# A change to a kernel

A Trainium2 kernel in Tile for eight cores. Each change is traced through the code before it is run; then its result is given, and at the end why.

## The inputs

From the reference program:

~~~python
kernel_name = 'mk_cond_resid_d1_seqx_r2_e96b3f'
_drawn_inputs = setup_float32
def setup_float32(seed: int=0):
    np.random.seed(seed)
    _w = jnp.asarray
    def _rec_inputs():
        import jax
        import jax.numpy as jnp
        _rk = jax.random.key(0)
        x = -0.0003929 + 0.9999 * jax.random.normal(jax.random.fold_in(_rk, 1), (128, 128, 512), jnp.float32)
        _lenS = 128 - jax.random.randint(jax.random.fold_in(_rk, 7), (128,), 0, max(1, 128 // 4) + 1, jnp.int32)
        _lenS2 = 128 - jax.random.randint(jax.random.fold_in(_rk, 8), (128,), 0, max(1, 128 // 4) + 1, jnp.int32)
        cond_2048 = 0.00782532 + 1.00527 * jax.random.normal(jax.random.fold_in(_rk, 11), (128, 1024), jnp.float32)
        return (x, cond_2048)
    x, cond_2048 = _rec_inputs()
    def _L0_cond_setup():
        import jax, jax.numpy as jnp
        import numpy as np
        B, S, D_MODEL, D_INNER, D_STATE = (4, 2048, 512, 1024, 16)
        key = jax.random.key(0)
        ks = jax.random.split(key, 12)
        inp = {'x': jax.random.normal(ks[0], (B, S, D_MODEL), jnp.float32), 't_emb': jax.random.normal(ks[1], (B, D_INNER), jnp.float32), 'W_in': jax.random.normal(ks[2], (2 * D_INNER, D_MODEL), jnp.float32) * 0.02, 'W_conv': jax.random.normal(ks[3], (D_INNER, 1, 4), jnp.float32) * 0.1, 'b_conv': jnp.zeros((D_INNER,), jnp.float32), 'ln_g': jnp.ones((D_INNER,), jnp.float32), 'ln_b': jnp.zeros((D_INNER,), jnp.float32), 'W_xproj': jax.random.normal(ks[4], (3 * D_STATE, D_INNER), jnp.float32) * 0.02, 'W_dt': jax.random.normal(ks[5], (D_STATE, D_STATE), jnp.float32) * 0.01, 'b_dt': jax.random.uniform(ks[6], (D_STATE,), jnp.float32) * 0.1, 'A_log': jax.random.normal(ks[7], (D_STATE,), jnp.float32) * 0.1, 'D': jnp.ones((D_INNER,), jnp.float32) * 0.1, 'W_out': jax.random.normal(ks[8], (D_MODEL, D_INNER), jnp.float32) * 0.02}
        return inp
    _L0_cond_all = _L0_cond_setup()
    _L0_cond_in = {k: v for k, v in _L0_cond_all.items() if k in ('W_in', 'W_conv', 'b_conv', 'ln_g', 'ln_b', 'W_xproj', 'W_dt', 'b_dt', 'A_log', 'D', 'W_out')}
    del _L0_cond_all
    return {'x': x, 'cond_2048': cond_2048, 'L0_cond_W_in': _L0_cond_in['W_in'], 'L0_cond_W_conv': _L0_cond_in['W_conv'], 'L0_cond_b_conv': _L0_cond_in['b_conv'], 'L0_cond_ln_g': _L0_cond_in['ln_g'], 'L0_cond_ln_b': _L0_cond_in['ln_b'], 'L0_cond_W_xproj': _L0_cond_in['W_xproj'], 'L0_cond_W_dt': _L0_cond_in['W_dt'], 'L0_cond_b_dt': _L0_cond_in['b_dt'], 'L0_cond_A_log': _L0_cond_in['A_log'], 'L0_cond_D': _L0_cond_in['D'], 'L0_cond_W_out': _L0_cond_in['W_out']}
def setup_float32(seed=0):
    import zlib
    import numpy as np
    out = dict(_drawn_inputs(seed))
    spreads = {'L0_cond_b_conv': (0.0, 0.1),
     'L0_cond_ln_g': (1.0, 0.2),
     'L0_cond_ln_b': (0.0, 0.1),
     'L0_cond_D': (0.10000000149011612, 0.6)}
    factors = {'L0_cond_W_dt': 34.564, 'L0_cond_b_dt': 27.367, 'L0_cond_A_log': 8.0}
    for name, (base, spread) in spreads.items():
        noise = np.random.default_rng([zlib.crc32(name.encode()), seed]).standard_normal(out[name].shape)
        drawn = base * np.exp(spread * noise) if base else spread * noise
        out[name] = jnp.asarray(drawn.astype(out[name].dtype))
    for name, factor in factors.items():
        out[name] = (out[name] * factor).astype(out[name].dtype)
    return out
def setup_inputs():
    return {k: jnp.asarray(v).astype(jnp.bfloat16) for k, v in setup_float32(0).items()}
~~~

## The kernel

This version passes the check below.

~~~python
from contextlib import ExitStack
import ml_dtypes
import numpy as np
import concourse.bass as bass
from concourse import mybir
from concourse.dve_ops import TENSOR_ADD_SAT
F32 = mybir.dt.float32
F16 = mybir.dt.float16
BF16 = mybir.dt.bfloat16
ACT = mybir.ActivationFunctionType
ALU = mybir.AluOpType
NB = 16
S = 128
DM = 512
DI = 1024
TB = 16
NK = S // TB
PREFIX = "L0_cond_"
def input_shard_spec():
    eight = ("core_a", "core_b", "hbm")
    return {"x": (eight, None, None), "cond_2048": (eight, None)}
def _constants():
    p = np.arange(128)
    j, tq, b = p // 32, (p // 8) % 4, p % 8
    t = tq * 4 + j
    dp = np.zeros((128, 4, 128), np.float16)
    for s in range(4):
        dp[(p + 32 * s) % 128, s, p] = 1
    pi = np.zeros((128, 128), np.float32)
    pi[p, t * 8 + b] = 1
    m48 = np.zeros((128, 48), np.float32)
    m48[:32, :32] = np.eye(32)
    rep = np.zeros((128, 128), np.float32)
    rep[p[:16], :] = (np.arange(128)[None, :] % 16 == np.arange(16)[:, None])
    first = [("idb", np.eye(128)), ("piT", pi.T)]
    half = [
        ("dp", dp.reshape(128, 512)),
        ("mtok", b[:, None] == np.arange(8)),
        ("rt", t[:, None] == np.arange(16)),
        ("mbd", (p // 16)[:, None] == np.arange(8)),
        ("mt4", tq[:, None] == np.arange(4)),
    ]
    brain = [
        ("pi", pi),
        ("m48", m48),
        ("rep", rep),
    ]
    return first, half, brain
def kernel(tc, ins, outs):
    nc = tc.nc
    ctx = ExitStack()
    with ctx:
        _body(ctx, tc, nc, ins, outs)
def _body(ctx, tc, nc, ins, outs):
    x, cond = ins["x"], ins["cond_2048"]
    W = {k[len(PREFIX):]: v for k, v in ins.items() if k.startswith(PREFIX)}
    out = outs[0]
    cst = ctx.enter_context(tc.sbuf_pool(name="cst", bufs=1))
    wrk = ctx.enter_context(tc.sbuf_pool(name="wrk", bufs=2))
    hp = ctx.enter_context(tc.sbuf_pool(name="hp", bufs=36))
    pu = ctx.enter_context(tc.psum_pool(name="pu", bufs=3))
    pb = ctx.enter_context(tc.psum_pool(name="pb", bufs=2))
    C = {}
    parts3 = _constants()
    def load_const(i, nm, dt, npdt, eng):
        arr = np.concatenate([np.asarray(v, np.float32) for _, v in parts3[i]], axis=1).astype(npdt)
        t_ = cst.tile(list(arr.shape), dt, name="k_" + nm)
        eng.dma_start(out=t_[:], in_=nc.inline_tensor(arr, name="c_" + nm)[:])
        o = 0
        for n, v in parts3[i]:
            C[n] = t_[:, o:o + v.shape[1]]
            o += v.shape[1]
    early = [True]
    flip = [0]
    def bank(dtype=F32):
        n = 512 if dtype == F32 else 1024
        if early[0]:
            flip[0] += 1
            if flip[0] % 5 > 1:
                return pu.tile([128, 2 * n], dtype, name="u", tag="u")[:, 0:n]
        return pb.tile([128, n], dtype, name="bank", tag="bank")[:, :]
    WT = []
    def fetch_win(r):
        wt = hp.tile([128, 2, DM], BF16, name="wt", tag="h")
        nc.sync.dma_start(out=wt[:], in_=W["W_in"][r * 128:(r + 2) * 128, :].rearrange("(a p) d -> p a d", p=128))
        WT.append((r, wt))
    ones = cst.tile([128, 128], F16, name="ones")
    nc.vector.memset(ones[:], 1.0)
    gb = cst.tile([128, DI], BF16, name="gb")
    nc.vector.memset(gb[:], 0.0)
    half = cst.tile([128, 2], F32, name="half")
    nc.vector.memset(half[:], 0.5)
    warm = cst.tile([128, 2], F32, name="warm")
    load_const(0, "ci", BF16, ml_dtypes.bfloat16, nc.sync)
    idb = C["idb"]
    wcr = cst.tile([8, 512], BF16, name="wcr")
    nc.scalar.dma_start(out=wcr[:], in_=W["W_conv"][:, :, :].rearrange("(o p) a q -> o (p a q)", p=128))
    load_const(1, "ch", F16, np.float16, nc.gpsimd)
    dp = C["dp"].rearrange("p (s n) -> p s n", s=4)
    fetch_win(0)
    xs = [wrk.tile([128, 2, DM], BF16, name="x", tag="x", bufs=4)]
    xq = x[:, :, :].rearrange("(g b) t d -> b t g d", g=2)
    for b, eng in enumerate((nc.scalar, nc.gpsimd, nc.sync, nc.scalar, nc.gpsimd, nc.sync, nc.scalar, nc.gpsimd)):
        eng.dma_start(out=xs[0][b::8, :, :], in_=xq[b, 0:TB])
    fetch_win(2)
    cnd = hp.tile([16, DI], BF16, name="cnd", tag="h")
    nc.gpsimd.dma_start(out=cnd[:], in_=cond[:, :])
    vrow = cst.tile([24, 128], BF16, name="vrow")
    for i, n in enumerate(("ln_g", "ln_b", "b_conv")):
        nc.scalar.dma_start(out=vrow[8 * i:8 * i + 8, :], in_=W[n][:].rearrange("(o p) -> o p", p=128))
    nc.scalar.activation(warm[:], half[:], ACT.Silu)
    fetch_win(4)
    fetch_win(6)
    load_const(2, "cb", BF16, ml_dtypes.bfloat16, nc.sync)
    wx = hp.tile([48, DI], BF16, name="wx", tag="h")
    nc.sync.dma_start(out=wx[:], in_=W["W_xproj"][:, :])
    nc.sync.dma_start(out=C["m48"][32:48, 32:48], in_=W["W_dt"][:, :].rearrange("a b -> b a"), allow_slow_non_contiguous=True)
    small = cst.tile([16, 2], BF16, name="small")
    nc.sync.dma_start(out=small[:, 0:1], in_=W["b_dt"][:].unsqueeze(1), allow_slow_non_contiguous=True)
    nc.sync.dma_start(out=small[:, 1:2], in_=W["A_log"][:].unsqueeze(1), allow_slow_non_contiguous=True)
    nc.gpsimd.dma_start(out=gb[16:17, :], in_=W["ln_g"][:].unsqueeze(0))
    nc.gpsimd.dma_start(out=gb[17:18, :], in_=W["ln_b"][:].unsqueeze(0))
    winT = cst.tile([128, 4, 2 * DI], BF16, name="winT")
    woutT = cst.tile([128, 8, DM], BF16, name="woutT")
    dbc = cst.tile([128, DI], BF16, name="dbc")
    nc.gpsimd.dma_start(out=dbc[:], in_=W["D"][:].partition_broadcast(128))
    xdr = [nc.dram_tensor(f"xrel{k}", [2, 128, DM], BF16) for k in range(NK)]
    def relay_x(k):
        if k < NK:
            for g in range(2):
                nc.sync.dma_start(out=xdr[k][g].rearrange("(t b) d -> b t d", b=8), in_=x[g * 8:g * 8 + 8, k * TB:(k + 1) * TB, :])
    def load_x(k):
        t_ = wrk.tile([128, 2, DM], BF16, name="x", tag="x", bufs=4)
        nc.sync.dma_start(out=t_[:], in_=xdr[k][:, :, :].rearrange("g p d -> p g d"))
        xs.append(t_)
    relay_x(1)
    wp = cst.tile([128, 8, 49], F16, name="wp")
    nc.vector.memset(wp[:], 1.0)
    zero16 = cst.tile([128, 16], F32, name="zero16")
    nc.vector.memset(zero16[:], 0.0)
    xr = cst.tile([128, 8, 2, 19, 8], F16, name="xr")
    nc.gpsimd.memset(xr[:, :, :, 0:3, :].rearrange("p c g t b -> p (c g) (t b)"), 0.0)
    NW = 2
    WYs, MSs = [], []
    for i in range(NW):
        ms = cst.tile([128, 2, 128], F16, name=f"ms{i}")
        nc.gpsimd.memset(ms[:], 0.0)
        MSs.append(ms)
        wy = cst.tile([128, 2, 16, 32], F16, name=f"wy{i}")
        nc.gpsimd.memset(wy[:], 0.0)
        WYs.append(wy)
    hzero = hp.tile([128, DI], F16, name="h", tag="h")
    nc.gpsimd.memset(hzero[:], 0.0)
    cvec = cst.tile([128, 56], F32, name="cvec")
    lng, lnb, bcv = cvec[:, 0:8], cvec[:, 8:16], cvec[:, 16:24]
    teT = cst.tile([128, 8, 2, 8], F32, name="teT")
    diagw = cst.tile([128, 8, 4, 128], F16, name="diagw")
    dg = cst.tile([128, 8, 128], F16, name="dg")
    mt4 = cst.tile([128, 4], F32, name="mt4")
    wraw = cst.tile([128, 8, 48], F16, name="wraw")
    srow = cst.tile([128, 2, 48], F32, name="srow")
    bda = cst.tile([128, 2], F32, name="bda")
    bB = hp.tile([128, 8, 128], F16, name="bB", tag="h")
    def turn_win():
        r, wt = WT.pop(0)
        pt = bank(BF16)
        for a in range(2):
            for kd in range(4):
                nc.tensor.transpose(pt[:, (kd * 2 + a) * 128:(kd * 2 + a + 1) * 128], wt[:, a, kd * 128:(kd + 1) * 128], idb)
        if early[0] and r % 4:
            nc.vector.tensor_copy(out=winT[:, :, r * 128:(r + 2) * 128], in_=pt.rearrange("p (k c) -> p k c", k=4))
        else:
            nc.scalar.copy(out=winT[:, :, r * 128:(r + 2) * 128], in_=pt.rearrange("p (k c) -> p k c", k=4))
    def warm_up():
        ps = bank()
        for _ in range(9):
            nc.tensor.matmul(ps, lhsT=ones[:], rhs=gb[:, 0:512], start=True, stop=True)
    def taps():
        pt = bank(BF16)
        for q in range(4):
            nc.tensor.transpose(pt[:, 8 * q:8 * q + 8], wcr[:].rearrange("o (p q) -> o q p", q=4)[:, q, :], idb[0:8, 0:8])
        nc.vector.tensor_copy(out=cvec[:, 24:56], in_=pt[:, 0:32])
    def diagonals(c):
        for q in range(4):
            nc.vector.tensor_scalar(out=diagw[:, c, q, :], in0=dp[:, 0, :], scalar1=cvec[:, 24 + q * 8 + c:25 + q * 8 + c], scalar2=None, op0=ALU.mult)
    def embedding():
        pt = bank(BF16)
        for c in range(8):
            nc.tensor.transpose(pt[:, 16 * c:16 * c + 16], cnd[:, c * 128:(c + 1) * 128], idb[0:16, 0:16])
        nc.vector.tensor_copy(out=teT[:].rearrange("p c g b -> p (c g b)"), in_=pt[:, 0:128])
    def vectors():
        pt = bank(BF16)
        nc.tensor.transpose(pt[:, 0:24], vrow[:], idb[0:24, 0:24])
        nc.vector.tensor_copy(out=cvec[:, 0:24], in_=pt[:, 0:24])
        nc.vector.tensor_copy(out=mt4[:], in_=C["mt4"])
        nc.gpsimd.tensor_copy(out=bB[:], in_=lnb.unsqueeze(2).to_broadcast([128, 8, 128]))
        for c in range(8):
            nc.gpsimd.tensor_tensor(out=dg[:, c, :], in0=dp[:, 0, :], in1=lng[:, c:c + 1].to_broadcast([128, 128]), op=ALU.mult)
    def project_weights():
        wps = bank()
        for c in range(8):
            nc.tensor.matmul(wps[:, c * 48:(c + 1) * 48], lhsT=wx[:, c * 128:(c + 1) * 128], rhs=C["m48"][0:48, :], start=True, stop=True)
        nc.vector.tensor_copy(out=wraw[:], in_=wps[:, 0:384].rearrange("p (c m) -> p c m", c=8))
        nc.vector.tensor_tensor(out=wp[:, :, 0:48], in0=wraw[:], in1=lng.unsqueeze(2).to_broadcast([128, 8, 48]), op=ALU.mult)
    def more_weights():
        srp = bank()
        for c in range(8):
            nc.tensor.matmul(srp[:, 0:48], lhsT=ones[:], rhs=wp[:, c, 0:48], start=(c == 0), stop=(c == 7))
        for c in range(8):
            nc.tensor.matmul(srp[:, 64:112], lhsT=bB[:, c, :], rhs=wraw[:, c, :], start=(c == 0), stop=(c == 7))
        nc.vector.tensor_copy(out=srow[:], in_=srp[:, 0:128].rearrange("p (a m) -> p a m", a=2)[:, :, 0:48])
        bap = bank()
        nc.tensor.matmul(bap[:, 0:2], lhsT=C["rep"][0:16, :], rhs=small[:], start=True, stop=True)
        nc.vector.tensor_copy(out=bda[:, 0:1], in_=bap[:, 0:1])
        nc.scalar.activation(bda[:, 1:2], bap[:, 1:2], ACT.Tanh)
        nc.vector.tensor_scalar(out=bda[:, 1:2], in0=bda[:, 1:2], scalar1=-0.01, scalar2=None, op0=ALU.mult)
    def late_weights():
        for r in range(8, 16, 2):
            fetch_win(r)
        wts = []
        for r in range(4):
            wt = hp.tile([128, DI], BF16, name="wt", tag="h")
            nc.sync.dma_start(out=wt[:], in_=W["W_out"][r * 128:(r + 1) * 128, :])
            wts.append(wt)
        for _ in range(4):
            turn_win()
            yield 0.6, 0.95, 0
        for r in range(4):
            pt = bank(BF16)
            for c in range(8):
                nc.tensor.transpose(pt[:, c * 128:(c + 1) * 128], wts[r][:, c * 128:(c + 1) * 128], idb)
            nc.scalar.copy(out=woutT[:, :, r * 128:(r + 1) * 128], in_=pt.rearrange("p (c m) -> p c m", c=8))
            yield 0.6, 0.95, 0
    ST = {}
    def front(k):
        st = ST[k] = {}
        if k:
            load_x(k)
            relay_x(k + 1)
        if k == 0:
            warm_up()
            turn_win()
            taps()
        pt = bank(BF16)
        for kd in range(4):
            for g in range(2):
                nc.tensor.transpose(pt[:, (kd * 2 + g) * 128:(kd * 2 + g + 1) * 128], xs[k][:, g, kd * 128:(kd + 1) * 128], C["piT"])
        xT = st["xT"] = wrk.tile([128, 4, 2, 128], BF16, name="xT", tag="xT", bufs=4)
        if k == 0:
            nc.vector.tensor_copy(out=xT[:].rearrange("p a b c -> p (a b c)"), in_=pt)
        else:
            nc.scalar.copy(out=xT[:].rearrange("p a b c -> p (a b c)"), in_=pt)
        if k == 0:
            diagonals(0)
            diagonals(1)
            embedding()
        if k:
            nc.gpsimd.tensor_copy(out=xr[:, :, :, 0:3, :].rearrange("p c g t b -> p (c g) (t b)"),
                                  in_=xr[:, :, :, 16:19, :].rearrange("p c g t b -> p (c g) (t b)"))
        yield 0.6, 0.95, 1.3
        xc = st["xc"] = wrk.tile([128, 8, 2, 224], F16, name="xc", tag="xc", bufs=2)
        def conv(cp):
            ps = bank()
            for a in range(2):
                c = cp * 2 + a
                for g in range(2):
                    for q in range(4):
                        nc.tensor.matmul(ps[:, a * 256 + g * 128:a * 256 + (g + 1) * 128], lhsT=diagw[:, c, q, :],
                                         rhs=xr[:, c, g, q:q + 16, :].rearrange("p (u j) b -> p j u b", j=4), start=(q == 0), stop=(q == 3))
            for a in range(2):
                c = cp * 2 + a
                nc.scalar.activation(xc[:, c, :, 96:224], ps[:, a * 256:(a + 1) * 256].rearrange("p (g n) -> p g n", g=2), ACT.Silu, bias=bcv[:, c:c + 1])
            for a in range(2):
                c = cp * 2 + a
                nc.gpsimd.tensor_copy(out=xc[:, c, :, 0:96], in_=xc[:, c, :, 128:224])
        for cp in range(4):
            if k == 0:
                if cp < 3:
                    turn_win()
                if cp == 1:
                    vectors()
            ps = bank()
            for a in range(2):
                c = cp * 2 + a
                o = ps[:, a * 256:(a + 1) * 256]
                for kd in range(4):
                    for g in range(2):
                        nc.tensor.matmul(o[:, g * 128:(g + 1) * 128], lhsT=winT[:, kd, c * 128:(c + 1) * 128], rhs=xT[:, kd, g, :].rearrange("p (j u b) -> p u j b", u=4, j=4), start=(kd == 0 and g == 0 and a == 0), stop=(kd == 3), skip_group_check=True)
                if a == 0:
                    yield -0.65, 0, 0
            dst = xr[:, cp * 2:cp * 2 + 2, :, 3:19, :].rearrange("p c g t b -> p (c g) t b")
            src = ps.rearrange("p (e t b) -> p e t b", e=4, t=16)
            emb = teT[:, cp * 2:cp * 2 + 2].rearrange("p c g b -> p (c g) b").unsqueeze(2).to_broadcast([128, 4, 16, 8])
            if early[0]:
                nc.vector.tensor_tensor(out=dst, in0=src, in1=emb, op=ALU.add)
                if k == 0 and cp < 3:
                    diagonals(2 * cp + 2)
                    diagonals(2 * cp + 3)
            else:
                nc.scalar.copy(out=dst, in_=src)
                nc.gpsimd.tensor_tensor(out=dst, in0=dst, in1=emb, op=ALU.add)
            yield 0.65, 0.5, 0.3
            if cp:
                conv(cp - 1)
                yield 1.15, 0.75, 0.3
        if k == 0:
            project_weights()
            more_weights()
        conv(3)
        yield 1.15, 0.75, 1.2
        ps = bank()
        psv = ps.rearrange("p (g n) -> p g n", g=2)
        for g in range(2):
            for c in range(8):
                nat = xc[:, c, g, 96:224]
                nc.tensor.matmul(psv[:, g, 0:128], lhsT=nat, rhs=nat, start=(c == 0 and g == 0), stop=(c == 7), skip_group_check=True)
                nc.tensor.matmul(psv[:, g, 128:177], lhsT=nat, rhs=wp[:, c, :], start=False, stop=(c == 7), skip_group_check=True)
        pr = st["pr"] = wrk.tile([128, 2, 177], F32, name="pr", tag="pr", bufs=1)
        nc.scalar.copy(out=pr[:], in_=psv[:, :, 0:177])
        yield 1.9, 0.35, 0
    def back(k):
        st = ST[k]
        xc, pr = st["xc"], st["pr"]
        e2 = wrk.tile([128, 2], F32, name="e2", tag="e2")
        for g in range(2):
            junk = wrk.tile([128, 128], F32, name="junk", tag="junk", bufs=1)
            nc.vector.tensor_tensor_reduce(out=junk[:], in0=pr[:, g, 0:128], in1=dp[:, 0, :], scale=1.0, scalar=0.0, op0=ALU.mult, op1=ALU.add, accum_out=e2[:, g:g + 1])
        sv = wrk.tile([128, 4, 2], F32, name="sv", tag="sv")
        ms = MSs[k % NW]
        nc.vector.tensor_scalar(out=sv[:, 0, :], in0=pr[:, :, 176], scalar1=-1.0 / DI, scalar2=None, op0=ALU.mult)
        nc.vector.tensor_tensor(out=sv[:, 3, :], in0=sv[:, 0, :], in1=sv[:, 0, :], op=ALU.mult)
        nc.vector.scalar_tensor_tensor(out=sv[:, 3, :], in0=e2[:], scalar=1.0 / DI, in1=sv[:, 3, :], op0=ALU.mult, op1=ALU.subtract)
        nc.vector.tensor_scalar(out=sv[:, 3, :], in0=sv[:, 3, :], scalar1=0.0, scalar2=1e-5, op0=ALU.max, op1=ALU.add)
        nc.gpsimd.tensor_tensor(out=sv[:, 1, :], in0=sv[:, 3, :], in1=half[:], op=ALU.pow)
        wide = [128, 2, 48]
        fast = early[0]
        ve = nc.vector if fast else nc.gpsimd
        q = wrk.tile(wide, F32, name="q", tag="q")
        q2 = wrk.tile(wide, F32, name="q2", tag="q2")
        ve.tensor_tensor(out=q[:], in0=srow[:, 0, :].unsqueeze(1).to_broadcast(wide), in1=sv[:, 0, :].unsqueeze(2).to_broadcast(wide), op=ALU.mult)
        ve.tensor_tensor(out=q[:], in0=q[:], in1=pr[:, :, 128:176], op=ALU.add)
        yield 0, 0, 0
        nc.vector.reciprocal(out=sv[:, 2, :], in_=sv[:, 1, :])
        nc.vector.tensor_copy(out=ms[:, :, 16:19], in_=sv[:, 0:3, :].rearrange("p a g -> p g a"))
        ve.tensor_tensor(out=q2[:], in0=srow[:, 1, :].unsqueeze(1).to_broadcast(wide), in1=sv[:, 1, :].unsqueeze(2).to_broadcast(wide), op=ALU.mult)
        ve.tensor_tensor(out=q[:], in0=q[:], in1=q2[:], op=ALU.add)
        ve.tensor_tensor(out=q[:], in0=q[:], in1=sv[:, 2, :].unsqueeze(2).to_broadcast(wide), op=ALU.mult)
        yield 0, 0, 0
        pm = bank()
        for gh in range(4):
            nc.tensor.matmul(pm[:, gh * 128:(gh + 1) * 128], lhsT=ms[:, gh // 2, :], rhs=dp[:, (4 - gh) % 4, :], start=True, stop=True)
        msT = wrk.tile([128, 512], F16, name="msT", tag="msT", bufs=1)
        nc.scalar.copy(out=msT[:], in_=pm)
        pr2 = bank()
        for gh in range(4):
            nc.tensor.matmul(pr2[:, gh:gh + 1], lhsT=dp[:, (4 - gh) % 4, :], rhs=ms[:, gh // 2, 18:19], start=True, stop=True)
        rs = wrk.tile([128, 4], F32, name="rs", tag="rs")
        nc.scalar.copy(out=rs[:], in_=pr2[:, 0:4])
        yield 0.5, 0.6, 0
        xn = st["xn"] = [wrk.tile([128, 2, 512], F16, name=f"xn{g}", tag=f"xn{g}", bufs=2) for g in range(2)]
        n2 = wrk.tile([128, 4], F32, name="n2", tag="n2")
        for gh in range(4):
            g, h = gh // 2, gh % 2
            ps = bank()
            for c4 in range(4):
                c = h * 4 + c4
                nc.tensor.matmul(ps[:, c4 * 128:(c4 + 1) * 128], lhsT=xc[:, c, g, (3 - gh) * 32:(3 - gh) * 32 + 128], rhs=dg[:, c, :], start=(c4 == 0), stop=False, skip_group_check=True)
            nc.tensor.matmul(ps, lhsT=msT[:, gh * 128:(gh + 1) * 128], rhs=gb[:, h * 512:(h + 1) * 512], start=False, stop=True, skip_group_check=True)
            nc.scalar.activation(xn[g][:, h, :], ps, ACT.Copy, scale=rs[:, gh:gh + 1])
            if gh == 1:
                yield 1.1, 1.15, 0
        for gh in range(4):
            g, h = gh // 2, gh % 2
            jk = wrk.tile([128, 512], BF16, name="jk", tag="jk", bufs=1)
            if fast:
                nc.vector.tensor_tensor_reduce(out=jk[:], in0=xn[g][:, h, :], in1=xn[g][:, h, :], scale=1.0, scalar=0.0, op0=ALU.mult, op1=ALU.add, accum_out=n2[:, gh:gh + 1])
            else:
                nc.scalar.activation(jk[:], xn[g][:, h, :], ACT.Square, accum_out=n2[:, gh:gh + 1])
            if gh == 1:
                yield 1.1, 1.75, 0
        n2b = wrk.tile([128, 4], BF16, name="n2b", tag="n2b")
        nc.scalar.copy(out=n2b[:], in_=n2[:])
        yield 0, 0, 0
        pn = bank()
        for gh in range(4):
            nc.tensor.matmul(pn[:, gh // 2:gh // 2 + 1], lhsT=dp[:, gh, :], rhs=n2b[:, gh:gh + 1], start=(gh % 2 == 0), stop=(gh % 2 == 1))
        sB = wrk.tile([128, 2], F32, name="sB", tag="sB")
        nc.scalar.copy(out=sB[:], in_=pn[:, 0:2])
        nc.gpsimd.tensor_tensor(out=sB[:], in0=sB[:], in1=half[:], op=ALU.pow)
        yield 0.15, 0.1, 0
        nc.vector.tensor_scalar(out=sB[:], in0=sB[:], scalar1=1.0, scalar2=None, op0=ALU.min)
        ve.tensor_tensor(out=q[:, :, 0:16], in0=q[:, :, 0:16], in1=sB[:].unsqueeze(2).to_broadcast([128, 2, 16]), op=ALU.mult)
        L = wrk.tile([128, 2, 3, 128], F16, name="L", tag="L", bufs=1)
        for g in range(2):
            ve.tensor_tensor(out=L[:, g, :, :].rearrange("p s (b d) -> p s b d", b=8),
                                    in0=q[:, g, :].rearrange("p (s d) -> p s d", s=3).unsqueeze(2).to_broadcast([128, 3, 8, 16]),
                                    in1=C["mtok"].unsqueeze(1).unsqueeze(3).to_broadcast([128, 3, 8, 16]), op=ALU.mult)
        yield 0, 0, 0
        yield 0, 0, 0
        sc = bank()
        scp = sc[:, 0:96].rearrange("p (g s t) -> p g s t", g=2, s=3)
        for g in range(2):
            for s_ in range(3):
                nc.tensor.matmul(scp[:, g, s_, :], lhsT=L[:, g, s_, :], rhs=C["rt"], start=True, stop=True)
        av = wrk.tile([128, 2, 16], F32, name="av", tag="av")
        nc.scalar.activation(av[:], scp[:, :, 2, :], ACT.Tanh, bias=bda[:, 0:1])
        scv = wrk.tile([128, 2, 2, 16], F32, name="scv", tag="scv")
        nc.scalar.copy(out=scv[:], in_=scp[:, :, 0:2, :])
        yield 0.2, 0.3, 0
        nc.vector.tensor_scalar(out=av[:], in0=av[:], scalar1=bda[:, 1:2], scalar2=1.0, op0=ALU.mult, op1=ALU.add)
        P = st["P"] = wrk.tile([128, 2, 16], F32, name="P", tag="P")
        for g in range(2):
            init = 1.0 if k == 0 else ST[k - 1]["P"][:, g, 15:16]
            nc.vector.tensor_tensor_scan(out=P[:, g, :], data0=av[:, g, :], data1=zero16[:], initial=init, op0=ALU.mult, op1=ALU.add)
        rP = wrk.tile([128, 2, 16], F32, name="rP", tag="rP")
        nc.vector.reciprocal(out=rP[:], in_=P[:])
        BT = wrk.tile([128, 2, 16], F32, name="BT", tag="BT")
        ve.tensor_tensor(out=BT[:], in0=scv[:, :, 0, :], in1=rP[:], op=ALU.mult)
        Lt = wrk.tile([128, 2, 224], F16, name="Lt", tag="Lt", bufs=1)
        for g in range(2):
            for lo, n, j0 in ((96, 4, 0), (0, 3, 1)):
                ve.tensor_tensor(out=Lt[:, g, lo:lo + 32 * n].rearrange("p (j u b) -> p j u b", j=n, u=4),
                                        in0=BT[:, g, :].rearrange("p (u j) -> p j u", j=4)[:, j0:j0 + n, :].unsqueeze(3).to_broadcast([128, n, 4, 8]),
                                        in1=C["mbd"].unsqueeze(1).unsqueeze(1).to_broadcast([128, n, 4, 8]), op=ALU.mult)
        hl = st["hl"] = wrk.tile([128, 2, 2, 16], F32, name="hl", tag="hl")
        ve.tensor_scalar(out=hl[:, 0], in0=rP[:], scalar1=10.0, scalar2=1.0, op0=ALU.mult, op1=ALU.mult)
        ve.tensor_scalar(out=hl[:, 1], in0=rP[:], scalar1=-10.0, scalar2=1.0, op0=ALU.mult, op1=ALU.mult)
        yield 0, 0, 0
        yield 0, 0, 0
        pw = bank()
        for gh in range(4):
            nc.tensor.matmul(pw[:, gh * 128:(gh + 1) * 128], lhsT=Lt[:, gh // 2, (3 - gh) * 32:(3 - gh) * 32 + 128], rhs=dp[:, 0, :], start=True, stop=True)
        WU = st["WU"] = wrk.tile([128, 4, 4, 128], F16, name="WU", tag="WU")
        for u in range(4):
            if fast and u % 2:
                nc.vector.tensor_scalar(out=WU[:, :, u, :], in0=pw.rearrange("p (a n) -> p a n", a=4), scalar1=mt4[:, u:u + 1], scalar2=None, op0=ALU.mult)
            else:
                nc.scalar.activation(WU[:, :, u, :], pw.rearrange("p (a n) -> p a n", a=4), ACT.Copy, scale=mt4[:, u:u + 1])
        CP = wrk.tile([128, 2, 16], F32, name="CP", tag="CP")
        ve.tensor_tensor(out=CP[:], in0=scv[:, :, 1, :], in1=P[:], op=ALU.mult)
        WY = st["WY"] = WYs[k % NW]
        for g in range(2):
            for u in range(4):
                nc.gpsimd.tensor_tensor(out=WY[:, g, u * 4:u * 4 + 4, u * 8:u * 8 + 8],
                                        in0=CP[:, g, u * 4:u * 4 + 4].unsqueeze(2).to_broadcast([128, 4, 8]),
                                        in1=C["mbd"].unsqueeze(1).to_broadcast([128, 4, 8]), op=ALU.mult)
        yield 0.5, 1.9, 0
    def inject(k, t, g):
        st = ST[k]
        u_ = pu.tile([128, DI], F32, name="u", tag="u")
        for h in range(2):
            gh = g * 2 + h
            r = 32 * ((t + gh) % 4)
            nc.tensor.matmul(u_[:, h * 512:(h + 1) * 512], lhsT=st["WU"][r:r + 32, gh, t // 4, :], rhs=st["xn"][g][r:r + 32, h, :], start=True, stop=True)
        return u_
    def burst(k, t):
        return [inject(k, t, g) for g in range(2)]
    def scan(k, t, g, u_):
        st = ST[k]
        hs = st.setdefault("h", {})
        prev = hzero if (k == 0 and t == 0) else (hs[t - 1, g] if t else ST[k - 1]["h"][TB - 1, g])
        hn = hs[t, g] = hp.tile([128, DI], F16, name="h", tag="h")
        nc.vector.custom_op(TENSOR_ADD_SAT, out=hn[:], in0=prev[:], in1=u_[:], s0=st["hl"][:, 0, g, t:t + 1], s1=st["hl"][:, 1, g, t:t + 1])
    def scan_step(k, t, us):
        for g in range(2):
            scan(k, t, g, us[g])
    def make_xd(k, g, h):
        xd = ST[k].setdefault("xd", {})
        if h == 0:
            xd[g] = wrk.tile([128, 2, 512], F16, name=f"xd{g}", tag=f"xd{g}", bufs=1)
        nc.gpsimd.tensor_tensor(out=xd[g][:, h, :], in0=ST[k]["xn"][g][:, h, :], in1=dbc[:, h * 512:(h + 1) * 512], op=ALU.mult)
    evs = [nc.dram_tensor(f"ev{i}", [8, 128, 2 * DM], BF16) for i in range(NK - 1)]
    ov = out[:, :, :].rearrange("(r g b) (k t) d -> k r g t b d", r=8, g=2, k=NK)
    ovb = out[:, :, :].rearrange("(r g b) (k t) d -> k g b t r d", r=8, g=2, k=NK)
    def y_rows(ps, k, g, h, us, first):
        st = ST[k]
        if first:
            nc.tensor.matmul(ps, lhsT=dp[:, g * 2 + h, :], rhs=st["xd"][g][:, h, :], start=True, stop=False, skip_group_check=True)
        for u in us:
            for j in range(4):
                t = u * 4 + j
                nc.tensor.matmul(ps[32 * j:32 * j + 32, :], lhsT=st["WY"][:, g, t, :], rhs=st["h"][t, g][:, h * 512:(h + 1) * 512], start=False, stop=(u == 3), skip_group_check=True)
    def phase_y(k):
        st = ST[k]
        st["yb"] = []
        for g in range(2):
            for h in range(2):
                ps = bank()
                y_rows(ps, k, g, h, (0, 1), True)
                yield -1.1, 0, 0
                y_rows(ps, k, g, h, (2, 3), False)
                yb = wrk.tile([128, 512], BF16, name="yb", tag="yb", bufs=5)
                nc.scalar.copy(out=yb[:], in_=ps)
                st["yb"].append(yb)
                yield 0.7, 0.5, 0
    def gates(k, mult):
        st = ST[k]
        st["sg"] = []
        for g in range(2):
            sg = wrk.tile([128, 2, 512], BF16, name="sg", tag="sg")
            st["sg"].append(sg)
            for h in range(2):
                ps = bank()
                for kd in range(4):
                    nc.tensor.matmul(ps, lhsT=st["xT"][:, kd, g, :], rhs=winT[:, kd, DI + h * 512:DI + (h + 1) * 512], start=(kd == 0), stop=(kd == 3))
                nc.scalar.activation(sg[:, h, :], ps, ACT.Silu)
                if mult:
                    yb = st["yb"][g * 2 + h]
                    nc.gpsimd.tensor_tensor(out=yb[:], in0=yb[:], in1=sg[:, h, :], op=ALU.mult)
                yield 1.0, 0.5, (1.3 if g and h else 0)
    def turn_z(k, g):
        st = ST[k]
        pt = bank(BF16)
        for c in range(8):
            nc.tensor.transpose(pt[:, c * 128:(c + 1) * 128], st["yb"][g * 2 + c // 4][:, (c % 4) * 128:(c % 4 + 1) * 128], C["pi"])
        zT = wrk.tile([128, 8, 128], BF16, name="zT", tag="zT")
        st.setdefault("zT", {})[g] = zT
        return pt, zT[:].rearrange("p a b -> p (a b)")
    def project(k, g, ps, cs, residual):
        if residual:
            nc.tensor.matmul(ps, lhsT=idb, rhs=xs[k][:, g, :], start=True, stop=False)
        for c in cs:
            nc.tensor.matmul(ps, lhsT=ST[k]["zT"][g][:, c, :], rhs=woutT[:, c, :], start=(c == 0 and not residual), stop=(c == 7))
    def phase3(k):
        st = ST[k]
        yield from gates(k, True)
        for g in range(2):
            pt, zf = turn_z(k, g)
            nc.scalar.copy(out=zf, in_=pt)
            yield 0.6, 0.95, 1.2
        st["ot"] = wrk.tile([128, 2, DM], BF16, name="ot", tag="ot")
        for g in range(2):
            ps = bank()
            project(k, g, ps, range(4), False)
            yield -1.05, 0, 0
            project(k, g, ps, range(4, 8), False)
            of = wrk.tile([128, DM], F32, name="of", tag="of", bufs=1)
            nc.scalar.copy(out=of[:], in_=ps)
            nc.gpsimd.tensor_tensor(out=st["ot"][:, g, :], in0=of[:], in1=xs[k][:, g, :], op=ALU.add)
            yield 1.05, 0.5, 0
    def gather(k):
        ot, ev = ST[k]["ot"], evs[k]
        with tc.collective(replica_groups=[list(range(8))], shared_outs=[ev[:, :, :]], sems=1) as cc:
            (recv,) = cc.sems
            cc.remote_dma_broadcast_einops(ev[:, :, :], ot[:].rearrange("p g d -> p (g d)"), remote_sem=recv, repeat="R p f -> S R p f", strict_dest=False)
            cc.wait_inc(recv, 16, acquire=[ev[:, :, :]])
        for r in range(8):
            for g in range(2):
                nc.sync.dma_start(out=ov[k, r, g], in_=ev[r, :, g * DM:(g + 1) * DM].rearrange("(t b) d -> t b d", b=8))
        yield 0, 0, 0
    every = winT[:].rearrange("p a b -> p (a b)").rearrange("p (g r d) -> p g r d", g=2, r=8)
    def pause(c):
        yield c, 0, 0
    def drain(*gens):
        gens = list(gens)
        while gens:
            for g_ in list(gens):
                if next(g_, None) is None:
                    gens.remove(g_)
    def chain(*gens):
        for g_ in gens:
            yield from g_
    class Clock:
        def __init__(self):
            self.pe = self.act = self.dve = self.half = 0.0
            self.banks = [0.0, 0.0]
            self.is_open = False
        def run(self, piece, ready=0.0):
            pe, act, _ = piece
            if abs(pe) > 0:
                if not self.is_open:
                    self.pe = max(self.pe, self.banks[0])
                self.pe = max(self.pe, ready) + abs(pe)
                self.is_open = pe < 0
            if act:
                self.act = max(self.act, self.pe + 0.15) + act
            if pe > 0:
                self.banks = [self.banks[1], max(self.act, self.pe) + 0.15]
        def inject(self):
            self.pe = max(self.pe, self.half + 0.1) + 0.4
            return self.pe
        def scan(self, ready, extra):
            self.half = max(self.dve, ready + 0.2) + 1.26
            self.dve = self.half + 1.26 + extra
    class Streams:
        def __init__(self, clock, *gens):
            self.clock = clock
            self.gens = [[g_, cost, head, head, 0.0] for g_, cost, head in gens]
            self.open = None
        def __bool__(self):
            return bool(self.gens)
        def step(self):
            e = self.open or min(self.gens, key=lambda e_: (max(e_[4] - self.clock.pe, 0.0), e_[2]))
            piece = next(e[0], None)
            if piece is None:
                self.gens.remove(e)
                self.open = None
                return 0.0
            self.clock.run(piece, e[4])
            pe, _, lag = piece
            self.open = e if pe < 0 else None
            e[2] += (1.0 - e[3]) * abs(pe) / max(e[1], 1e-3)
            e[4] = self.clock.pe + lag
            return abs(pe)
    E = mybir.EngineType
    with tc.manual_schedule(engines={E.PE, E.DVE, E.Pool, E.Activation}):
        drain(front(0))
        chain_ = back(0)
        f1 = front(1)
        fill = {0: 1, 2: 1, 4: 1, 6: 1, 7: 1, 9: 1, 10: 2}
        n = 0
        while next(chain_, None) is not None:
            for _ in range(fill.get(n, 0)):
                next(f1, None)
            n += 1
        early[0] = False
        clock = Clock()
        us = burst(0, 0)
        ready = clock.inject()
        for k in range(NK - 1):
            side = back(k + 1)
            a_cost, b_cost = (5.0 if k == 0 else 18.0), 12.2
            a_gen = late_weights() if k == 0 else chain(phase_y(k - 1), phase3(k - 1))
            if k:
                a_gen = chain(a_gen, pause(2.0), gather(k - 1))
                a_cost += 2.0
            if k + 2 < NK:
                b_gen = front(k + 2)
            else:
                b_gen, b_cost = iter(()), 0.0
            streams = Streams(clock, (a_gen, a_cost, 0.0), (b_gen, b_cost, 0.0))
            pre = f1 if k == 0 else iter(())
            total = a_cost + b_cost + 4.2
            spent, first = 0.0, 0
            for t in range(TB):
                scan_step(k, t, us)
                clock.scan(ready, 0.15)
                if t + 1 < TB:
                    us = burst(k, t + 1)
                    ready = clock.inject()
                pre_spent = 0.0
                while pre_spent < 1.6 or clock.is_open:
                    piece = next(pre, None)
                    if piece is None:
                        break
                    clock.run(piece)
                    pre_spent += abs(piece[0])
                if not pre_spent:
                    while streams.open:
                        spent += streams.step()
                    piece = next(side, None)
                    if piece:
                        clock.run(piece)
                        spent += piece[0]
                    while streams and spent < (t + 1 - first) * total / (TB - first):
                        spent += streams.step()
                else:
                    first = t + 1
                if t in (8, 9, 12, 13):
                    i = (8, 9, 12, 13).index(t)
                    make_xd(k, i // 2, i % 2)
            drain(side)
            while streams:
                streams.step()
            us = burst(k + 1, 0)
            ready = clock.inject()
        k = NK - 1
        st = ST[k]
        st["yb"], st["ot"] = {}, wrk.tile([128, 2, DM], BF16, name="ot", tag="ot")
        half_t = TB // 2
        seq = [(t, g) for t in range(half_t) for g in range(2)] + [(t, g) for g in range(2) for t in range(half_t, TB)]
        queue = {seq[0]: us[0], seq[1]: us[1]}
        main = chain(phase_y(k - 1), phase3(k - 1), pause(0.5), gather(k - 1), gates(k, False))
        ys = {}
        cc_stack = ExitStack()
        def multiply(g, h):
            yb = wrk.tile([128, 512], BF16, name="yb", tag="yb", bufs=5)
            nc.vector.tensor_tensor(out=yb[:], in0=ys[g, h], in1=st["sg"][g][:, h, :], op=ALU.mult)
            st["yb"][g * 2 + h] = yb
        def finish_z(g):
            pt, zf = turn_z(k, g)
            nc.scalar.copy(out=zf[:, 0:512], in_=pt[:, 0:512])
            if g:
                nc.vector.tensor_copy(out=zf[:, 512:1024], in_=pt[:, 512:1024])
            else:
                nc.scalar.copy(out=zf[:, 512:1024], in_=pt[:, 512:1024])
        def finish_o(g):
            ps = bank()
            project(k, g, ps, range(8), True)
            nc.scalar.copy(out=st["ot"][:, g, :], in_=ps)
            cc.remote_dma_broadcast_einops(every[:, g], st["ot"][:, g, :], remote_sem=cc.sems[g], repeat="R p f -> S p R f")
        def store(g):
            cc.wait_inc(cc.sems[g], 16, acquire=[every[:, g]])
            for b in range(8):
                (nc.scalar if g and b % 2 else nc.sync).dma_start(out=ovb[k, g, b], in_=every[b::8, g])
        for i, (t, g) in enumerate(seq):
            scan(k, t, g, queue.pop((t, g)))
            if i + 2 < len(seq):
                queue[seq[i + 2]] = inject(k, *seq[i + 2])
            spent = 0.0
            while spent < 1.25 or clock.is_open:
                piece = next(main, None)
                if piece is None:
                    break
                clock.run(piece)
                spent += abs(piece[0])
            if i in (16, 17, 19, 20):
                j = (16, 17, 19, 20).index(i)
                make_xd(k, j // 2, j % 2)
            if i == 22:
                drain(main)
                cc = cc_stack.enter_context(tc.collective(replica_groups=[list(range(8))], shared_outs=[every], sems=2))
            if i in (23, 24):
                h = i - 23
                ys[0, h] = bank()
                y_rows(ys[0, h], k, 0, h, range(4), True)
            if i in (24, 25):
                multiply(0, i - 24)
            if i == 26:
                finish_z(0)
            if i == 28:
                finish_o(0)
            if i == 29:
                acc = pu.tile([128, DI], F32, name="u", tag="u")
                for h in range(2):
                    ys[1, h] = acc[:, h * 512:(h + 1) * 512]
                    y_rows(ys[1, h], k, 1, h, range(3), True)
        for h in range(2):
            y_rows(ys[1, h], k, 1, h, (3,), False)
        for h in range(2):
            multiply(1, h)
        finish_z(1)
        finish_o(1)
        store(0)
        store(1)
        cc_stack.close()
~~~

## The check

Each version is built for the chip and then run in the instruction-level simulator with its race detector on. The run must end, and the outputs must be finite and agree with the reference within bounds. A version can fail by a data race, a semaphore race, a deadlock, NaN or inf, wrong values, a read of memory that it has not written, or a refusal by the build. The simulator fills memory that was never written with NaN and refuses most reads of bytes that still belong to an earlier tile. Tile gives a tile its slot at its first write; tiles of one tag take their slots in the order in which the code first writes them, while other ready work may be reordered; a deadlock over slots is found when the kernel is built.

## Change 1, to the kernel above

~~~diff
--- before.py
+++ after.py
@@ -57,7 +57,7 @@
     out = outs[0]
     cst = ctx.enter_context(tc.sbuf_pool(name="cst", bufs=1))
     wrk = ctx.enter_context(tc.sbuf_pool(name="wrk", bufs=2))
-    hp = ctx.enter_context(tc.sbuf_pool(name="hp", bufs=36))
+    hp = ctx.enter_context(tc.sbuf_pool(name="hp", bufs=18))
     pu = ctx.enter_context(tc.psum_pool(name="pu", bufs=3))
     pb = ctx.enter_context(tc.psum_pool(name="pb", bufs=2))
     C = {}
@@ -81,10 +81,10 @@
         return pb.tile([128, n], dtype, name="bank", tag="bank")[:, :]
     WT = []
     def fetch_win(r):
-        wt = hp.tile([128, 2, DM], BF16, name="wt", tag="h")
+        wt = hp.tile([128, 2, DM], BF16, name="wt", tag="h0", bufs=18)
         nc.sync.dma_start(out=wt[:], in_=W["W_in"][r * 128:(r + 2) * 128, :].rearrange("(a p) d -> p a d", p=128))
         WT.append((r, wt))
-    ones = cst.tile([128, 128], F16, name="ones")
+    ones = hp.tile([128, 128], F16, name="ones", tag="h1", bufs=20)
     nc.vector.memset(ones[:], 1.0)
     gb = cst.tile([128, DI], BF16, name="gb")
     nc.vector.memset(gb[:], 0.0)
@@ -93,7 +93,7 @@
     warm = cst.tile([128, 2], F32, name="warm")
     load_const(0, "ci", BF16, ml_dtypes.bfloat16, nc.sync)
     idb = C["idb"]
-    wcr = cst.tile([8, 512], BF16, name="wcr")
+    wcr = hp.tile([8, 512], BF16, name="wcr", tag="h1", bufs=20)
     nc.scalar.dma_start(out=wcr[:], in_=W["W_conv"][:, :, :].rearrange("(o p) a q -> o (p a q)", p=128))
     load_const(1, "ch", F16, np.float16, nc.gpsimd)
     dp = C["dp"].rearrange("p (s n) -> p s n", s=4)
@@ -103,16 +103,16 @@
     for b, eng in enumerate((nc.scalar, nc.gpsimd, nc.sync, nc.scalar, nc.gpsimd, nc.sync, nc.scalar, nc.gpsimd)):
         eng.dma_start(out=xs[0][b::8, :, :], in_=xq[b, 0:TB])
     fetch_win(2)
-    cnd = hp.tile([16, DI], BF16, name="cnd", tag="h")
+    cnd = hp.tile([16, DI], BF16, name="cnd", tag="h1", bufs=20)
     nc.gpsimd.dma_start(out=cnd[:], in_=cond[:, :])
-    vrow = cst.tile([24, 128], BF16, name="vrow")
+    vrow = hp.tile([24, 128], BF16, name="vrow", tag="h1", bufs=20)
     for i, n in enumerate(("ln_g", "ln_b", "b_conv")):
         nc.scalar.dma_start(out=vrow[8 * i:8 * i + 8, :], in_=W[n][:].rearrange("(o p) -> o p", p=128))
     nc.scalar.activation(warm[:], half[:], ACT.Silu)
     fetch_win(4)
     fetch_win(6)
     load_const(2, "cb", BF16, ml_dtypes.bfloat16, nc.sync)
-    wx = hp.tile([48, DI], BF16, name="wx", tag="h")
+    wx = hp.tile([48, DI], BF16, name="wx", tag="h1", bufs=20)
     nc.sync.dma_start(out=wx[:], in_=W["W_xproj"][:, :])
     nc.sync.dma_start(out=C["m48"][32:48, 32:48], in_=W["W_dt"][:, :].rearrange("a b -> b a"), allow_slow_non_contiguous=True)
     small = cst.tile([16, 2], BF16, name="small")
@@ -149,7 +149,7 @@
         wy = cst.tile([128, 2, 16, 32], F16, name=f"wy{i}")
         nc.gpsimd.memset(wy[:], 0.0)
         WYs.append(wy)
-    hzero = hp.tile([128, DI], F16, name="h", tag="h")
+    hzero = hp.tile([128, DI], F16, name="h", tag="h1", bufs=20)
     nc.gpsimd.memset(hzero[:], 0.0)
     cvec = cst.tile([128, 56], F32, name="cvec")
     lng, lnb, bcv = cvec[:, 0:8], cvec[:, 8:16], cvec[:, 16:24]
@@ -160,7 +160,7 @@
     wraw = cst.tile([128, 8, 48], F16, name="wraw")
     srow = cst.tile([128, 2, 48], F32, name="srow")
     bda = cst.tile([128, 2], F32, name="bda")
-    bB = hp.tile([128, 8, 128], F16, name="bB", tag="h")
+    bB = hp.tile([128, 8, 128], F16, name="bB", tag="h1", bufs=20)
     def turn_win():
         r, wt = WT.pop(0)
         pt = bank(BF16)
@@ -174,7 +174,7 @@
     def warm_up():
         ps = bank()
         for _ in range(9):
-            nc.tensor.matmul(ps, lhsT=ones[:], rhs=gb[:, 0:512], start=True, stop=True)
+            nc.tensor.matmul(ps, lhsT=ones[:], rhs=ones[:].unsqueeze(1).to_broadcast([128, 4, 128]), start=True, stop=True)
     def taps():
         pt = bank(BF16)
         for q in range(4):
@@ -219,7 +219,7 @@
             fetch_win(r)
         wts = []
         for r in range(4):
-            wt = hp.tile([128, DI], BF16, name="wt", tag="h")
+            wt = hp.tile([128, DI], BF16, name="wt", tag="h0", bufs=18)
             nc.sync.dma_start(out=wt[:], in_=W["W_out"][r * 128:(r + 1) * 128, :])
             wts.append(wt)
         for _ in range(4):
@@ -323,8 +323,8 @@
         xc, pr = st["xc"], st["pr"]
         e2 = wrk.tile([128, 2], F32, name="e2", tag="e2")
         for g in range(2):
-            junk = wrk.tile([128, 128], F32, name="junk", tag="junk", bufs=1)
-            nc.vector.tensor_tensor_reduce(out=junk[:], in0=pr[:, g, 0:128], in1=dp[:, 0, :], scale=1.0, scalar=0.0, op0=ALU.mult, op1=ALU.add, accum_out=e2[:, g:g + 1])
+            junk = wrk.tile([128, 512], BF16, name="jk", tag="jk", bufs=1)
+            nc.vector.tensor_tensor_reduce(out=junk[:, 0:128], in0=pr[:, g, 0:128], in1=dp[:, 0, :], scale=1.0, scalar=0.0, op0=ALU.mult, op1=ALU.add, accum_out=e2[:, g:g + 1])
         sv = wrk.tile([128, 4, 2], F32, name="sv", tag="sv")
         ms = MSs[k % NW]
         nc.vector.tensor_scalar(out=sv[:, 0, :], in0=pr[:, :, 176], scalar1=-1.0 / DI, scalar2=None, op0=ALU.mult)
@@ -372,7 +372,7 @@
         for gh in range(4):
             g, h = gh // 2, gh % 2
             jk = wrk.tile([128, 512], BF16, name="jk", tag="jk", bufs=1)
-            if fast:
+            if fast and h:
                 nc.vector.tensor_tensor_reduce(out=jk[:], in0=xn[g][:, h, :], in1=xn[g][:, h, :], scale=1.0, scalar=0.0, op0=ALU.mult, op1=ALU.add, accum_out=n2[:, gh:gh + 1])
             else:
                 nc.scalar.activation(jk[:], xn[g][:, h, :], ACT.Square, accum_out=n2[:, gh:gh + 1])
@@ -432,12 +432,9 @@
             nc.tensor.matmul(pw[:, gh * 128:(gh + 1) * 128], lhsT=Lt[:, gh // 2, (3 - gh) * 32:(3 - gh) * 32 + 128], rhs=dp[:, 0, :], start=True, stop=True)
         WU = st["WU"] = wrk.tile([128, 4, 4, 128], F16, name="WU", tag="WU")
         for u in range(4):
-            if fast and u % 2:
-                nc.vector.tensor_scalar(out=WU[:, :, u, :], in0=pw.rearrange("p (a n) -> p a n", a=4), scalar1=mt4[:, u:u + 1], scalar2=None, op0=ALU.mult)
-            else:
-                nc.scalar.activation(WU[:, :, u, :], pw.rearrange("p (a n) -> p a n", a=4), ACT.Copy, scale=mt4[:, u:u + 1])
+            nc.scalar.activation(WU[:, :, u, :], pw.rearrange("p (a n) -> p a n", a=4), ACT.Copy, scale=mt4[:, u:u + 1])
         CP = wrk.tile([128, 2, 16], F32, name="CP", tag="CP")
-        ve.tensor_tensor(out=CP[:], in0=scv[:, :, 1, :], in1=P[:], op=ALU.mult)
+        nc.gpsimd.tensor_tensor(out=CP[:], in0=scv[:, :, 1, :], in1=P[:], op=ALU.mult)
         WY = st["WY"] = WYs[k % NW]
         for g in range(2):
             for u in range(4):
@@ -459,7 +456,7 @@
         st = ST[k]
         hs = st.setdefault("h", {})
         prev = hzero if (k == 0 and t == 0) else (hs[t - 1, g] if t else ST[k - 1]["h"][TB - 1, g])
-        hn = hs[t, g] = hp.tile([128, DI], F16, name="h", tag="h")
+        hn = hs[t, g] = hp.tile([128, DI], F16, name=f"h{g}", tag=f"h{g}", bufs=(18, 20)[g])
         nc.vector.custom_op(TENSOR_ADD_SAT, out=hn[:], in0=prev[:], in1=u_[:], s0=st["hl"][:, 0, g, t:t + 1], s1=st["hl"][:, 1, g, t:t + 1])
     def scan_step(k, t, us):
         for g in range(2):
@@ -607,7 +604,7 @@
         drain(front(0))
         chain_ = back(0)
         f1 = front(1)
-        fill = {0: 1, 2: 1, 4: 1, 6: 1, 7: 1, 9: 1, 10: 2}
+        fill = {0: 1, 2: 1, 4: 1, 6: 1, 7: 1, 9: 1, 10: 1}
         n = 0
         while next(chain_, None) is not None:
             for _ in range(fill.get(n, 0)):
@@ -628,7 +625,7 @@
                 b_gen = front(k + 2)
             else:
                 b_gen, b_cost = iter(()), 0.0
-            streams = Streams(clock, (a_gen, a_cost, 0.0), (b_gen, b_cost, 0.0))
+            streams = Streams(clock, (a_gen, a_cost, 0.0), (b_gen, b_cost, 0.35 if k else 0.0))
             pre = f1 if k == 0 else iter(())
             total = a_cost + b_cost + 4.2
             spent, first = 0.0, 0
@@ -652,7 +649,7 @@
                     if piece:
                         clock.run(piece)
                         spent += piece[0]
-                    while streams and spent < (t + 1 - first) * total / (TB - first):
+                    while streams and spent < max((t + 1 - first) * total / (TB - first), min(2.3 * (t + 1), 10.5) if k else 0.0):
                         spent += streams.step()
                 else:
                     first = t + 1
~~~

### Trace

1. The diff, hunk by hunk.
 - `hp` default `bufs` 36 to 18; tag "h" is split into "h0" (18 slots) and "h1" (20 slots), each slot 2048 B.
 - `wt` tiles go to "h0"; `ones`, `wcr`, `cnd`, `vrow`, `wx`, `hzero` and `bB` go to "h1". Three of these leave `cst`.
 - `warm_up` reads `ones` by broadcast instead of `gb`.
 - `junk` becomes a bf16 tile of tag "jk".
 - The first squares split between ScalarE and VectorE; `WU` goes wholly to ScalarE; `CP` goes to GpSimd.
 - `scan` takes `h{g}`.
 - `fill[10]` 2 to 1; `b_gen` head 0.35; a larger early spend for k ≥ 1.

2. Does SBUF still fit? `hp` is 38 × 2048 = 77824 B. `cst` without the moved tiles: constants 2216, `gb` 2048, half/warm/small 20, `winT` 16384, `woutT` 8192, `dbc` 2048, `wp` 784, `zero16` 64, `xr` 4864, `ms` 1024, `wy` 4096, `cvec` 224, `teT` 512, `diagw` 8192, `dg` 2048, the rest 1176: 53892 B. `wrk`: x and xT 16384, xc 14336, xn 8192, WU 8192, yb 5120, xd/sg/zT/ot 16384, of 2048, pr 1416, L 1536, q/q2 1536, msT and jk 2048, Lt 896, the small ones 2480: 80568 B. The sum is 212284 B. Padding to 32 B adds about 388: 212672 B. The Trainium skill's SBUF page gives 224 KiB less 16 KiB of scratch, 212992 B. At most about 320 B remain. It fits, tightly; a reservation not printed would be the only threat.

3. How are slots handed out? In the passing code tag "h" holds 8 early tiles, then 32 states of k=0 and 8 late weights: 48 tiles in 36 slots. All 32 states stay live until `phase_y(0)` in k=1. Strict rotation would give tiles 44 to 47 the slots of the first states, still live, and that would lock. So any free slot serves, and the test is the live count: tiles with a reader emitted later.

4. "h0" in k=0. The first four `wt` are read by `turn_win` in `front(0)` and are dead. The `pre` generator has 7 pieces left: t=0 takes 0.65 and 1.15; t=1 takes 0.65, 0.65 and 1.15; t=2 takes 1.15 and 1.9. So `first` is 3 and `late_weights` starts at t=3, with 4 states live: 4 + 8 = 12 of 18. Later, states t+1 plus weights 8-p must stay within 18, so p ≥ t-9 weights must be turned before step t. The quota is 21.4/13 = 1.646 a step. By the end of t=12 about 16.5 is spent, some 3 of it by `side`, so about 13 of 17 on streams and five or more weights are turned; t=13 needs 4. By t=14 about 16.7 of 17 is done; t=15 needs 6. It holds.

5. "h0" in k=1, the tightest place. 16 states of k=0 are live, leaving slots for t=0 and t=1. If `scan(1,2,0)` were emitted before any release, then `burst(1,3)` would wait on it through the "u" slots while the releasing `y_rows` stood behind on TensorE: a lock. Does a release come in time? Spend is at least `min(2.3*(t+1), 10.5)`. At t=0: `phase_y` piece 1.1 (open), 0.7, total 1.8 < 2.3; stream a has head 0.09 against b's 0.35, so a again: `y_rows(…,h=1,(0,1))`, total 2.9. That is the last read of states 0 to 7 of g=0, so eight slots are freed before t=1. At t=1 the 0.7 piece frees the other eight. The lock does not occur.

6. "h1" in k=1: 20 - 16 leaves t=0..3. At t=1 spend reaches 4.7 with g=1, h=0 opened. At t=2: 0.7 gives 5.4, `side` adds 0.5, 5.9 < 6.9, a's head 0.27 < 0.35, so g=1, h=1, (0,1) is emitted. Eight slots are free before t=4 needs one. For k=6, `b_gen` is empty and is simply removed; the 2.3 floor gives the same sequence. Middle k have the same 2.3 floor.

7. Last chunk. Each `i` runs pieces until 1.25 and closed: i=0 completes g=0, h=0; i=1 completes g=0, h=1; i=3 completes g=1. `scan(7,1,0)` comes at i=2 and needs at most the second spare slot. Closed.

8. "h1" start: seven early tiles. `hzero` lives to `scan(0,0,1)`; the rest are last read in `front(0)`. The count is at most 17 of 20. Each is wholly written in the part that is read, before its read.

9. `fill[10]: 1` leaves `f1` inside `cp == 2`, after `yield -0.65`, its bank half accumulated. Which pool? Counting `bank()`: `front(0)` makes 21; `pt` 22; `pm`, `pr2` 23, 24; cp0 25; `gh` 26 to 29; `pn` 30; cp1 31; `sc` 32; conv 33; cp2 is 34. 34 % 5 = 4, so it is a `pu` tile. `pw` is 35, in `pb`. Then `burst(0,0)` adds two "u" tiles: 3 of 3. Before `burst(0,1)` both scans of t=0 are emitted, so their slots free up; the held tile still counts one: 3 of 3 again. The pre loop at t=0 then closes it. By the free-pool rule of step 3 there is no lock. The bank's `start` is only on the first matmul, and the injects write other banks, so, by the Trainium skill's PSUM page, its bits survive.

10. After the resume, `early[0]` is False, so `dst` goes by `nc.scalar.copy` plus a GpSimd add on SBUF. GpSimd never sees PSUM. The values agree up to an fp16 rounding, as in later chunks.

11. `warm_up`: rhs is `ones` viewed [128, 4, 128], step 0, 512 columns for a 512-column bank; both operands fp16; the result is never read. `gb` keeps its memset before the two row DMAs. No reader lost.

12. `junk[:, 0:128]` is bf16, and the sum goes to fp32 `e2`; the existing `jk` call has that form. With one slot, the users are on VectorE and ScalarE (in `back(0)`, gh 0 ScalarE, gh 1 VectorE). Each waits only on an earlier emitted one, so there is no cycle. `n2` columns are disjoint, and `n2b` follows them all.

13. `CP` on GpSimd reads `scv` and `P`, both SBUF fp32; `WY` follows it on GpSimd, and Tile places the wait. `WU` on ScalarE reads `pw` with `mt4` as scale, as the even `u` already did.

14. Does running stream a ahead break other tags? `xd` (1 slot): `phase_y(k-1)` ends by about t=3, and `make_xd(k)` starts at t=8. `WYs` is rewritten at side step 12, after its reads. `x` and `xT`: k-1 to k+2 live, 4 of 4. `xc` 2 of 2. All hold.

15. The riskiest access is `scan(1,2,0)` taking an "h0" slot; it is closed by `min(2.3 * (t + 1), 10.5)` with the 0.35 head, which emits the freeing `y_rows` at t=0. Next come the `pu` tile held over two bursts and the at most 320 B of SBUF. No fault was found; the forecast is a pass, with residual risk in a build lock or a lack of space.

Verdict before the run: it passes the check (chance of passing: 85 in 100).

### Result

The version passed the check.

## Why change 1 passed

A near version deadlocked:

~~~text
concourse.bass_interp.DeadlockException: Deadlock detected!
Tile h1_5099 (needed by I-5100, InstCustomDveAnt from kernel.py::460) is waiting for a slot of tag 'h1' (without tag= or offset=, a tile's tag is its name) of pool 'hp' (bufs=20); all of that tag's slots are held by h1_4260, h1_4315, h1_4350, h1_4394, h1_4445, h1_4481, h1_4524, h1_4569, h1_4612, h1_4665, h1_4714, h1_4766, h1_4788, h1_4841, h1_4873, h1_4938, h1_4948, h1_4993, h1_5028, h1_5062.
Tile u_5129 (needed by I-5130, InstMatmult from kernel.py::451) is waiting for a slot of tag 'u' (without tag= or offset=, a tile's tag is its name) of pool 'pu' (bufs=3); all of that tag's slots are held by u_5067, u_5101, u_5104.
[cut]
~~~

From that version to this one:

~~~diff
--- before.py
+++ after.py
@@ -650,5 +650,5 @@
                         clock.run(piece)
                         spent += piece[0]
-                    while streams and spent < (t + 1 - first) * total / (TB - first):
+                    while streams and spent < max((t + 1 - first) * total / (TB - first), min(2.3 * (t + 1), 10.5) if k else 0.0):
                         spent += streams.step()
                 else:
~~~

The tight place is chunk k=6, where `b_gen` is empty: `total` is 20 + 0 + 4.2 = 24.2, or 1.5125 a step.

Without the floor, spend ends t=0 at 1.8, t=1 at 3.6 and t=2 at 5.2. At t=3 the 0.7 piece and a 1.1 side piece make 7.0, above 6.05. At t=4 another 1.1 makes 8.1, above 7.5625. So the `y_rows(…, (0, 1), True)` of g=1, h=1 is emitted only at t=5, after `burst(6, 6)`.

But `scan(6,4,1)` needs a 21st "h1" slot: 16 states of k=5 plus four of k=6 hold all 20. This is likely h1_5099. VectorE stops there, the three "u" tiles stay held, and u_5129, likely the first of `burst(6,6)`, stops TensorE before the freeing `y_rows`. A slot frees only after its tile's last reader (the code's order and the message).

With `min(2.3 * (t + 1), 10.5)`, spend goes 2.9, 4.7, 7.0: that `y_rows` is emitted at t=2, freeing eight slots before t=4. In k=1 to 5, 36.4/16 = 2.275 already gives this sequence.

On a chip. No chip run of this version is shown, and a pass in the simulator leaves that open.

The trace in hindsight. Step 6 decided it: its "For k=6, `b_gen` is empty" sequence recounts to 2.9, 4.7, 7.0 and closes the real risk, without saying that the old quota fails there.

Step 15 is false: "closed by `min(2.3 * (t + 1), 10.5)`" for `scan(1,2,0)`. In k=1 the quota 2.275 already exceeds 1.8, so the same `y_rows` is emitted at t=0 without the floor.

Step 5 is false in "the tightest place": k=6 is, with 1.5125 a step but for the floor, and on "h1" rather than "h0".

Step 2's sum leaves at most about 320 B; the pass settles that space suffices. Step 3's free-slot rule was inferred; the message's list of holders agrees. The pass also settles step 9's held "u" tile.

To carry over. When slots of a ring are cut and the work that frees them is paced by a cost quota, recompute the quota for every chunk, above all one where a stream is empty, and check that the last reader is emitted before the burst that would wait behind the stalled scan.
